# A change to a kernel

A Trainium2 kernel in raw Bass. Each change is traced through the code before it is run; then its result is given, and at the end why.

## The inputs

From the reference program:

~~~python
kernel_name = 'mk_hybrid_d1_jaxref_r8_d2a28d'
~~~

The reference program's inputs, by name, type and shape:

~~~text
L0_attn_a_x: float32 [32, 256, 128]
L0_attn_a_W_qkv: float32 [384, 128]
L0_attn_a_b_qkv: float32 [384]
L0_attn_a_W_out: float32 [128, 128]
L0_attn_a_b_out: float32 [128]
L0_attn_b_Wq: float32 [128, 128]
L0_attn_b_Wk: float32 [128, 128]
L0_attn_b_Wv: float32 [128, 128]
L0_attn_b_Wp: float32 [128, 128]
L0_attn_b_pos_emb_k: float32 [256, 8]
L0_ffn_gate_w: float32 [32, 128]
L0_ffn_gate_bias: float32 [32]
L0_ffn_w_gate: float32 [32, 64, 128]
L0_ffn_w_up: float32 [32, 64, 128]
L0_ffn_w_down: float32 [32, 128, 64]
L0_ffn_sh_gate: float32 [128, 128]
L0_ffn_sh_up: float32 [128, 128]
L0_ffn_sh_down: float32 [128, 128]
~~~

## The kernel

This version passes the check below. Parts that the changes do not touch are left out, as marked.

~~~python
import concourse.bass as bass
from concourse import mybir
from contextlib import ExitStack
BATCH, T, D = 32, 256, 128
P = 128
HALVES = T // P
H = 16
HD = D // H
TOPK = int(T * 0.3)
NE, NI = 32, 64
EB = NE * NI // P
NBLK = EB + 1
NG, GSZ = 8, NE // 8
REL = 128
# ... lines 15 to 17 left out
J = 8
# ... lines 19 to 27 left out
class Own:
    def __init__(self, eng, sem):
        self.eng, self.sem, self.n = eng, sem, 0
    def mark(self, ins):
        ins.then_inc(self.sem, 1)
        self.n += 1
        return self.n
    def need(self, n):
        self.eng.wait_ge(self.sem, n)
    def link(self, ins):
        self.need(self.mark(ins))
    def end(self):
# ... lines 40 to 42 left out
        self.eng.sem_clear(self.sem)
        self.n = 0
def build(nc, x, W_qkv, b_qkv, W_out, b_out, Wq, Wk, Wv, Wp, pos, gate_w, gate_bias,
# ... lines 46 to 50 left out
    AX = mybir.AxisListType.X
    ctx = ExitStack()
    with ctx:
        def sb(name, shape, dt=f32):
            return ctx.enter_context(nc.sbuf_tensor(name, shape, dt))
        def sem(name):
            return ctx.enter_context(nc.semaphore(name))
        bank = [ctx.enter_context(nc.psum_tensor(f"bank{i}", [P, 512], f32)) for i in range(8)]
        misc = bank[6:8]
        xres = sb("xres", [P, BATCH * HALVES, D])
# ... lines 61 to 68 left out
        bo = sb("bo", [P, D])
# ... lines 70 to 79 left out
        gbias = sb("gbias", [P, NE])
# ... lines 81 to 83 left out
        half_pow = sb("half_pow", [P, HALVES])
        eps_t = sb("eps_t", [P, HALVES])
        stats = sb("stats", [P, HALVES, 6])
        mv = sb("mv", [P, HALVES, 2])
        vareps = sb("vareps", [P, HALVES])
        rstd = sb("rstd", [P, HALVES])
        xn = sb("xn", [P, HALVES, D])
        xT = sb("xT", [P, T])
# ... lines 92 to 101 left out
        GT = 16
        NB4 = 4
        actx = ctx.enter_context(ExitStack())
        def ab(name, shape, dt=f32):
            return actx.enter_context(nc.sbuf_tensor(name, shape, dt))
        SS = ab("SS", [P, NB4, GT, T])
        spare = SS[:, 2:4, :, :].rearrange("p a t k -> p (a t k)")
        stage = spare[:, 0:3 * EB * P].rearrange("p (w k c) -> p w k c", w=3, k=EB)
        pext = spare[0:HD, 3 * EB * P:3 * EB * P + 2 * T + J]
        WGROUPS = 3 * EB // 4
        sctx = ctx.enter_context(ExitStack())
        def sb_setup(name, shape):
            return sctx.enter_context(nc.sbuf_tensor(name, shape, f32))
        nat = sb_setup("nat", [P, 11, P])
        gnat = sb_setup("gnat", [NE, D])
        pnat = sb_setup("pnat", [P, 2, HD])
        s_ones = sem("s_ones")
        s_const = sem("s_const")
# ... lines 120 to 125 stand in the diff
        s_trc = sem("s_trc")
        s_rep = sem("s_rep")
        s_pext = sem("s_pext")
        s_px = sem("s_px")
        s_setv = sem("s_setv")
        b_egd = b_qkv.rearrange("(w r e g d) -> w e g d r", w=3, r=2, e=2, g=4)
        x_dram = x.rearrange("b (h p) d -> p (b h) d", p=P)
        out_dram = out.rearrange("b (h p) d -> p (b h) d", p=P)
# ... lines 134 to 144 stand in the diff
                    for g in range(4):
                        row = PAD32 * g + PAD16 * e
                        sp.dma_start(bqs[row:row + HD, :, e], b_egd[0, e, g], allow_slow_non_contiguous=True).then_inc(s_w, 16)
# ... lines 148 to 162 stand in the diff
                    pool.memset(ident[:, :], 0.0), pool.memset(mask_h16[:, :], 1.0),
                    pool.memset(half_pow[:, :], -0.5), pool.memset(eps_t[:, :], EPS),
                ]
                one[-1].then_inc(s_ones, 1)
                pool.wait_ge(s_ones, 1)
                pool.affine_select(out=ident[:, :], in_=ident[:, :], compare_op=ALU.not_equal, fill=1.0, base=0,
                                   pattern=[[-1, P]], channel_multiplier=1)
                pool.affine_select(out=mask_h16[:, :], in_=mask_h16[:, :], compare_op=ALU.is_ge, fill=0.0, base=0,
                                   pattern=[[-HD, H]], channel_multiplier=1).then_inc(s_ones, 1)
                pool.wait_ge(s_ones, 2)
                pool.affine_select(out=mask_h16[:, :], in_=mask_h16[:, :], compare_op=ALU.is_ge, fill=0.0, base=HD - 1,
                                   pattern=[[HD, H]], channel_multiplier=-1).then_inc(s_const, 1)
# ... lines 175 to 181 stand in the diff
                        last.then_inc(s_tr, 1)
                nc.tensor.transpose(bank[5][:, 0:NE], gnat[:, :], ident[0:NE, 0:NE])
                for k in range(2):
                    last = nc.tensor.transpose(bank[4][0:HD, 64 + k * P:64 + (k + 1) * P], pnat[:, k, :], ident[:, :])
# ... lines 186 to 191 stand in the diff
            @block.vector
            def _(dve):
                own = Own(dve, sem("set_own"))
                nc.vector.memset(bqs[:, :, :], 0.0).then_inc(s_setv, 1)
                nc.vector.memset(wksT[:, :, :], 0.0)
                own.link(nc.vector.memset(wqsT[:, :, :], 0.0))
                NJ = 11
                def put(n, src):
# ... lines 200 to 219 left out
                mid = T - J + (J - 1) - REL
# ... lines 221 to 224 left out
                nc.vector.tensor_copy(pext[:, mid + 2 * REL:], pext[:, mid + 2 * REL - 1:mid + 2 * REL].to_broadcast([HD, tail])).then_inc(s_pext, 1)
# ... lines 226 to 230 left out
        def norm_dve(dve, own, b, s):
            rows = xres[:, bass.ds(b * HALVES, HALVES), :]
# ... lines 233 to 237 left out
            n.then_inc(s["mv"], 1)
            dve.wait_ge(s["rstd"], b + 1)
# ... lines 240 to 242 left out
            n.then_inc(s["xn"], 1)
        def norm_pool(pool, own, b, s):
            pool.wait_ge(s["mv"], b + 1)
            own.link(pool.tensor_tensor(vareps[:, :], mv[:, :, 1], eps_t[:, :], ALU.add))
            pool.tensor_tensor(rstd[:, :], vareps[:, :], half_pow[:, :], ALU.pow).then_inc(s["rstd"], 1)
            own.end()
        def sems(tag, names):
            return {n: sem(f"{tag}_{n}") for n in names.split()}
# ... lines 251 to 272 left out
        mxs = ab("mxs", [P, NB4, GT])
        acc = ab("acc", [P, 3, NB4, GT])
        nt = ab("nt", [P, 2, GT])
        tmp = ab("tmp", [P, GT])
        shift = ab("shift", [P, GT])
        hi_t = ab("hi_t", [P, 2, GT])
        kk = ab("kk", [P, 2, GT])
        osum = ab("osum", [P, 2, T])
        rinv8 = ab("rinv8", [P, HALVES, 8])
        zt = ab("zt", [P, 2, T])
# ... lines 283 to 293 stand in the diff
        ones128 = ab("ones128", [P, 1])
# ... lines 295 to 301 stand in the diff
        PT = bank[3:5]
        O = bank[5]
        o_all = O[:, 0:HALVES * H * VW].rearrange("p (n w) -> p n w", w=VW)
        def runs(t, lag=0, n=GROUPS):
            return not isinstance(t, int) or 0 <= t - lag < n
        def first(t, n):
            return isinstance(t, int) and t == n
        def wait(eng, sm, v):
            if not (isinstance(v, int) and v <= 0):
                eng.wait_ge(sm, v)
        M0, M1 = misc
        USES = ({"xT": -1, "q0": -1, "q1": -1, "k": -1, "qn": -1, "qtok": -1, "oT": 2, "mom": -1, "v": -1},
                {"n0": 2, "f0": 1, "ktok": -1, "gram": -1, "n1": 2, "f1": 1, "y": 2})
        def before(m, b, what):
            order = USES[m]
            first = sum(lag == -1 for lag in order.values())
# ... lines 318 to 335 left out
        def m0_before(b, what):
            return before(0, b, what)
# ... lines 338 to 347 left out
            with eng.Fori(*BODY) as i:
                for u in range(4):
                    step(i * 4 + u, i * 2 + u // 2, u)
            for i in (BODY[1], BODY[1] + 1):
                for u in range(4):
                    if 4 * i + u <= GROUPS + 3:
                        step(4 * i + u, 2 * i + u // 2, u)
        with nc.Block() as block:
# ... lines 356 to 365 stand in the diff
                                                half_p[:, :].rearrange("p (i h) -> p i h", i=HALVES), ALU.pow))
                    pool.tensor_scalar(kap[:, par, :, :], sig[:, par, :, :], 1.0 / (T ** 0.5 * T * DENS), None, ALU.mult)
                    own.link(pool.tensor_scalar(nt0[:, par, :, :], sig[:, par, :, :], -Z0 / T ** 0.5, None, ALU.mult))
                    pool.sem_inc(s["u0"], 2)
                def biased_rows(n):
                    wait(pool, s["m0c"], n + 1)
                    pool.sem_inc(s["pgate"], 1)
                    pool.tensor_tensor(qtok[:, :, :], qtok[:, :, :], bq[:, :].unsqueeze(1).to_broadcast([P, HALVES, D]), ALU.add).then_inc(s["qrows"], 1)
                front(0)
                pool.memset(half_p[:, :], 0.5)
                pool.memset(ones128[:, :], 1.0)
                pool.memset(mask_bd[:, :, :], 1.0).then_inc(s["ini"], 1)
                pool.wait_ge(s["ini"], 1)
                pool.affine_select(out=mask_bd[:, :, :], in_=mask_bd[:, :, :], compare_op=ALU.is_ge, fill=0.0, base=0,
                                   pattern=[[-HD, H], [0, HD]], channel_multiplier=1).then_inc(s["ini"], 1)
                pool.iota(iota[:, :, :], [[0, GT], [1, 15]], base=1, channel_multiplier=0,
                          allow_small_or_imprecise_dtypes=True)
                pool.wait_ge(s["ini"], 2)
                pool.affine_select(out=mask_bd[:, :, :], in_=mask_bd[:, :, :], compare_op=ALU.is_ge, fill=0.0, base=HD - 1,
# ... lines 385 to 390 stand in the diff
                    bb = t // 2 if isinstance(t, int) else b
                    ahead = not isinstance(bb, int) or 0 <= bb < BATCH - 1
                    def move(k, done, prev, out):
                        wait(pool, s["signs"], signs(t, ("c1", "c2")[k]))
                        kp = kap[:, par, 8 * (u % 2):8 * (u % 2) + 8, :].rearrange("p h i -> p (h i)")
                        pool.sem_inc(s["pgate"], 1)
                        own.link(pool.tensor_scalar(shift[:, :], acc[:, k, u, :], float(T - 2 * TARGET), -0.5 * GAIN[k], ALU.add, ALU.mult))
                        own.link(pool.tensor_tensor(shift[:, :], shift[:, :], kp, ALU.mult))
                        pool.tensor_tensor(out, prev, shift[:, :], ALU.add).then_inc(s[done], 1)
                        pool.wait_ge(s[done], t + 1)
                    def xrow2(b):
                        if isinstance(b, int):
                            return xres[:, b * HALVES:(b + 1) * HALVES, :]
                        return xres[:, bass.ds(b * HALVES, HALVES), :]
                    def outsiders(lag, heads):
                        if not runs(t, lag):
                            return
                        for h in heads:
                            wait(pool, s["pused"], 8 * (t - lag) + h - 3)
                            pool.sem_inc(s["pgate"], 1)
                            for i in range(HALVES):
                                c = 2 * h + i
                                last = pool.tensor_scalar(gone[:, h % 4, i, :], SS[:, (u - lag) % 4, c, :], mid[:, (u - lag) % 4, 0, c:c + 1], 0.0,
                                                          ALU.subtract, ALU.min)
# ... lines 415 to 425 stand in the diff
                    if runs(t):
                        move(0, "u1", nt0[:, par, 8 * (u % 2):8 * (u % 2) + 8, :].rearrange("p h i -> p (h i)"), nt[:, 0, :])
                    if not even and ahead:
                        biased_rows(m0_before(bb, "qtok"))
                    if runs(t, 2):
                        wait(pool, s["okay"], t - 1)
                    outsiders(2, (0, 1))
# ... lines 433 to 435 left out
                    if not even and ahead:
                        guess(bb + 1, (par + 1) % 2)
                    outsiders(2, (4, 5))
                    if even and runs(bb, 0, BATCH):
                        wait(pool, s["m0c"], m0_before(bb - 1, "v") + 1)
                        wait(pool, s["pv"], 4 * (t - 2))
                        pool.sem_inc(s["pgate"], 1)
                        pool.tensor_tensor(vaug4[:, par, :, :, 0:HD],
                                           vraw[:, :, :].rearrange("p (t h) d -> p t h d", t=HALVES),
                                           bv[:, :].rearrange("p (h d) -> p h d", d=HD).unsqueeze(1).to_broadcast([P, HALVES, H, HD]),
                                           ALU.add).then_inc(s["vput"], 1)
                        wait(pool, s["xn"], bb + 1)
                        pool.sem_inc(s["pgate"], 1)
                        rows = xrow2(bb)
                        pool.tensor_tensor(rows, rows, bo[:, :].unsqueeze(1).to_broadcast([P, HALVES, D]), ALU.add).then_inc(s["biased"], 1)
                    if u == 3:
                        own.end()
# ... lines 453 to 458 stand in the diff
                    sp.dma_start(px[HD * n:HD * n + HD, :], pext[:, J - 1 - j:J - 1 - j + T + (A - 1) * J]).then_inc(s_px, 16)
                def step(t, b, u):
                    par = u // 2 % 2
                    if not runs(t):
                        return
                    wait(sp, s["evac"], GT * t + GT)
                    sp.sem_inc(s["spgate"], 1)
                    wait(sp, s["pused"], 8 * (t - 3))
                    sp.sem_inc(s["spgate"], 1)
                    sp.dma_start(max_rows, mxs[:, u, :]).then_inc(s["copied"], 16)
                    sp.dma_start(q4x[:, u, :, :], q4[:, par, 2 * (u % 2):2 * (u % 2) + 2, :]).then_inc(s["copied"], 16)
                    sp.dma_start(k4x[:, u, :], k4[:, par, u % 2, :]).then_inc(s["copied"], 16)
                    wait(sp, s["copied"], COPIED * (t + 1))
                    sp.sem_inc(s["spgate"], 1)
                    rows = max_rows.rearrange("q (e g i) -> e g i q", e=2, i=HALVES)
                    for e in range(2):
                        sp.dma_start(q4x[HD + PAD16 * e:P:PAD32, u, e, :].rearrange("g (i q) -> g i q", i=HALVES), rows[e],
                                     allow_slow_non_contiguous=True).then_inc(s["turned"], 16)
                    wait(sp, s["turned"], TURNED * (t + 1))
                    sp.sem_inc(s["spgate"], 1)
                schedule(sp, step)
            @block.tensor
            def _(pe):
                def use0(n):
                    wait(pe, s["m0c"], n)
                def use1(n):
                    wait(pe, s["m1c"], n)
                def turn_x(b, n):
                    pe.wait_ge(s["xn"], b + 1)
# ... lines 488 to 502 left out
                def queries(n):
                    use0(n)
                    nc.tensor.matmul(M0[:, 0:T], wqT_a[:, :], xT[:, :], start=True, stop=True).then_inc(s["m0"], 1)
# ... lines 506 to 529 left out
                wait(pe, s["m0c"], 5)
                k_rows(0)
                q_rows(5)
                pe.wait_ge(s["ini"], 3)
                moments(1)
                wait(pe, s["m1c"], 2)
                spreads(6)
                values(7)
                def rows(h):
                    return slice(PAD32 * (h % 4), PAD32 * (h % 4 + 1))
                def free_bank(t, h):
                    wait(pe, s["evac"], GT * t + (-2, 0)[h] if h < 2 else GT * t + 2 * h - 4)
# ... lines 542 to 554 left out
                def step(t, b, u):
                    even = u % 2 == 0
                    bb = t // 2 if isinstance(t, int) else b
                    front = not isinstance(bb, int) or 0 <= bb < BATCH - 1
                    def judged():
                        wait(pe, s["failed"], t - 1)
                        use1(m1_before(bb, "f0" if even else "f1"))
                        nc.tensor.matmul(M1[0:1, 0:GT + 1], ones128[:, :], fail[:, :], start=True, stop=True).then_inc(s["m1"], 1)
# ... lines 563 to 565 left out
                    def remove(h, k):
# ... lines 567 to 569 left out
                        if k == HALVES - 1:
                            last.then_inc(s["pused"], 1)
                    def weigh(g, v, h):
                        if not runs(g):
                            return
                        wait(pe, s["pt"], 8 * g + h + 2)
                        if h == 0:
                            wait(pe, s["oc"], g)
                            wait(pe, s["vput"], bb - 1 if even else bb)
# ... lines 579 to 583 left out
                        last.then_inc(s["pv"], 1)
                    def turn_weights(groups):
                        for n in groups:
                            pe.wait_ge(s_stage, 48)
                            wait(pe, s["wtc"], n - 1)
                            for k in range(4):
                                last = nc.tensor.transpose(PT[n % 2][:, k * P:(k + 1) * P], stage[:, n // 4, 4 * (n % 4) + k, :], ident[:, :])
                            last.then_inc(s["wt"], 1)
                    def turn_sums():
                        wait(pe, s["oc"], t - 3)
# ... lines 594 to 598 left out
                    def turn_o():
                        pe.wait_ge(s["on"], 2 * (bb - 1))
# ... lines 601 to 604 left out
                    def project_o():
                        wait(pe, s["m0c"], m0_before(bb, "oT") + 1)
# ... lines 607 to 611 left out
                    if first(t, 1):
                        pe.wait_ge(s["wtc"], WGROUPS)
                    for d in range(4):
# ... lines 615 to 624 left out
                        if d == 2 and front:
                            if even:
                                project(1, m0_before(bb, "q1"))
                            else:
                                wait(pe, s["m1c"], m1_before(bb, "gram") + 1)
                                spreads(m0_before(bb, "mom"))
                        if runs(g):
                            wait(pe, s["turned"], TURNED * (g + 1))
                            wait(pe, s["pt"], 8 * g + a)
# ... lines 634 to 662 left out
                        if d == 3:
                            if even and front:
                                wait(pe, s["m0c"], m0_before(bb, "k") + 1)
# ... lines 666 to 674 left out
            def _(act):
                own = Own(act, s["aown"])
                def take_x(n):
# ... lines 678 to 680 left out
                    nc.scalar.activation(xTc[:, :], xT[:, :], ACT.Identity, bias=xsum[:, 1:2]).then_inc(s["m0c"], 1)
                def take_q(m, b, par, n):
                    wait(act, s["m0"], n + 1)
                    wait(act, s["copied"], COPIED * 2 * (b - 1))
# ... lines 685 to 689 left out
                    last.then_inc(s["m0c"], 1)
                def take_v(b, n):
                    wait(act, s["m0"], n + 1)
                    wait(act, s["vput"], b)
                    nc.scalar.copy(vraw[:, :, :].rearrange("p n d -> p (n d)"), M0[:, 0:T]).then_inc(s["m0c"], 1)
                def take_qn(n):
                    wait(act, s["m0"], n + 1)
                    nc.scalar.activation(qnat[:, :], M0[:, 0:T], ACT.Identity, bias=bnat[:, 0:1]).then_inc(s["m0c"], 1)
                def take_k(n):
                    wait(act, s["m1"], n + 1)
                    nc.scalar.copy(ktok[:, :, :].rearrange("p i d -> p (i d)"), M1[:, 0:T]).then_inc(s["m1c"], 1)
                def take_qr(n):
                    wait(act, s["m0"], n + 1)
                    nc.scalar.copy(qtok[:, :, :].rearrange("p i d -> p (i d)"), M0[:, 0:T]).then_inc(s["m0c"], 1)
# ... lines 704 to 711 left out
                def exponentials(g, h):
                    if not runs(g):
                        return
                    wait(act, s["pused"], 8 * g + h + 1)
                    wait(act, s["pv"], 4 * g + h // 2 - 1)
                    nc.scalar.activation(pT[:, h % 4, :, :].rearrange("p t i -> p (t i)"), PT[h % 2][:, :], ACT.Exp,
                                         scale=SCALE_A).then_inc(s["pt"], 1)
                def step(t, b, u):
                    par, even = u // 2 % 2, u % 2 == 0
                    bb = t // 2 if isinstance(t, int) else b
                    front = not isinstance(bb, int) or 0 <= bb < BATCH - 1
                    def count(tt, k, uu, bias, ready, done, part=range(GT)):
                        if part[0] == 0:
                            wait(act, s[ready], tt + 1)
                        for c in part:
                            wait(act, s["signs"], signs(t, done, c) - 1)
                            nc.scalar.activation(junk[:, c % 2, :], SS[:, uu % 4, c, :], ACT.Sign, bias=bias(c),
                                                 accum_out=acc[:, k, uu % 4, c:c + 1]).then_inc(s["signs"], 1)
# ... lines 730 to 733 left out
                    for h in range(9):
# ... lines 735 to 738 left out
                        if h == 4 and runs(t, 2):
                            f1 = m1_before(bb, "f0" if even else "f1")
                            wait(act, s["m1"], f1 + 1)
                            nc.scalar.copy(flags[:, :], M1[0:1, 0:GT + 1]).then_inc(s["m1c"], 1)
                        if runs(t):
                            k, j = h // 3, h % 3
                            ready, done, bias = PASS[k]
                            if h == 0:
                                wait(act, s["evac"], GT * t + GT)
# ... lines 748 to 759 left out
                        if not even and h == 4 and runs(bb, 2, BATCH):
                            wait(act, s["m0"], m0_before(bb, "oT") + 1)
                            nc.scalar.copy(oT[:, :], M0[:, 0:T]).then_inc(s["m0c"], 1)
                        if not even and front and h == 8:
                            take_v(bb + 1, m0_before(bb, "v"))
                        if h == 8 and runs(t, 3):
                            wait(act, s["pv"], 4 * (t - 2))
                            nc.scalar.copy(osum[:, :, :].rearrange("p c i -> p (c i)"), O[:, :]).then_inc(s["oc"], 1)
# ... lines 768 to 771 left out
            def _(dve):
                own = Own(dve, s["own"])
                V = nc.vector
                def statistics(b):
                    for h in range(HALVES):
                        n = own.mark(V.bn_stats(stats[:, h, :], xrow(b, h)))
                    own.need(n)
                    for h in range(HALVES):
                        n = V.bn_aggr(mv[:, h, :], stats[:, h, :])
                    n.then_inc(s["mv"], 1)
                def xrow(b, h):
# ... lines 783 to 793 stand in the diff
                def take_mom(b, n):
                    wait(dve, s["m0"], n + 1)
                    dve.sem_inc(s["gate"], 1)
                    wait(dve, s["qrows"], b + 1)
                    V.tensor_tensor(prod[:, :, :].rearrange("p n d -> p (n d)"), M0[:, 0:T], qtok[:, :, :].rearrange("p i d -> p (i d)"),
                                    ALU.mult).then_inc(s["m0c"], 1)
                    wait(dve, s["m0c"], n + 1)
                    own.link(V.tensor_reduce(var[:, :], prod[:, :, :], AX, ALU.add))
# ... lines 802 to 808 stand in the diff
                own.link(V.memset(va[:, :, HD:VW], 1.0))
                dve.wait_ge(s["ini"], 3)
                take_g(1)
                take_mom(0, 6)
                own.end()
                def step(t, b, u):
                    par, even = u // 2 % 2, u % 2 == 0
                    bb = t // 2 if isinstance(t, int) else b
                    front = not isinstance(bb, int) or 0 <= bb < BATCH - 1
                    tail = runs(bb, 2, BATCH)
                    z1 = (u + 3) % 4
                    z2 = (u + 2) % 4
                    def evac(h):
                        if not runs(t, -1):
                            return
                        if h % HALF == 0 and runs(t, 3):
                            wait(dve, s["out"], 8 * (t - 3) + h + HALF)
                            dve.sem_inc(s["gate"], 1)
                        wait(dve, s["scores"], 8 * (t + 1) + h + 1)
                        for i in range(HALVES):
                            c = 2 * h + i
                            V.tensor_scalar(SS[:, (u + 1) % 4, c, :], S[h % 3][:, i * T:(i + 1) * T], 1.0, -3.0e38, ALU.mult, ALU.max,
                                            accum_out=mxs[:, (u + 1) % 4, c:c + 1]).then_inc(s["evac"], 1)
                    def largest(lag, p, between):
# ... lines 833 to 843 left out
                        for i in range(2):
                            own.need(n - 1 + i)
                            m = own.mark(V.max(L[:, y, 2 * p + i, 0:8], zt[:, i, :]))
                        next(between, None)
                        for i in range(2):
                            own.need(m - 1 + i)
                            n = own.mark(V.match_replace(zt[:, i, :], L[:, y, 2 * p + i, 0:8], zt[:, i, :], GONE))
                        next(between, None)
                        for i in range(2):
                            own.need(n - 1 + i)
                            m = own.mark(V.max(L[:, y, 2 * p + i, 8:16], zt[:, i, :]))
                        next(between, None)
                    def picks():
# ... lines 857 to 884 stand in the diff
                        sums = M1[:, :].rearrange("p (i h w) -> p i h w", i=HALVES, h=8)
                        own.link(V.reciprocal(rinv8[:, :, :], sums[:, :, :, HD]))
                        q = 8 * (u % 2)
                        V.tensor_tensor(onrm[:, :, :].rearrange("p i (h d) -> p i h d", d=HD)[:, :, q:q + 8, :], sums[:, :, :, 0:HD],
                                        rinv8[:, :, :].unsqueeze(3).to_broadcast([P, HALVES, 8, HD]), ALU.mult).then_inc(s["m1c"], 1)
                        wait(dve, s["m1c"], n1 + 1)
                        dve.sem_inc(s["on"], 1)
                    def checked():
                        if runs(t, 2):
                            check_flags()
                        yield
                    def check_flags():
                        n1 = m1_before(bb, "f0" if even else "f1")
                        wait(dve, s["m1c"], n1 + 1)
                        dve.sem_inc(s["gate"], 1)
                        redo(dve, V, z2)
                        dve.sem_inc(s["okay"], 1)
                    def take_weights(groups):
                        for n in groups:
                            dve.wait_ge(s["wt"], n + 1)
                            V.tensor_copy((wgT, wuT, wdT)[n // 4][:, 4 * (n % 4):4 * (n % 4 + 1), :].rearrange("p k c -> p (k c)"),
                                          PT[n % 2][:, :]).then_inc(s["wtc"], 1)
                    if first(t, 2):
                        dve.wait_ge(s_xr, 48)
                        dve.wait_ge(s_px, 16 * 2 * J)
                    if even and front:
                        statistics(bb + 1)
                    chosen = picks()
                    for h in range(8):
                        evac(h)
# ... lines 915 to 921 stand in the diff
                            next(chosen, None)
                        if h == 1 and runs(t, 1):
                            wait(dve, s["upper"], t)
                            dve.sem_inc(s["gate"], 1)
                        if h == 2 and runs(t, 4):
                            normalise()
                        if front and not even:
                            if h == 1:
                                take_g(m1_before(bb, "gram"))
                            if h == 5:
                                take_mom(bb + 1, m0_before(bb, "mom"))
                        if h == 7 and not even and tail:
# ... lines 934 to 949 stand in the diff
                def redo(dve, V, z):
                    slow = Own(dve, s["slow"])
                    any_failed = dve.value_load(flags[0:1, GT:GT + 1], min_val=0, max_val=P * GT)
                    with dve.If(any_failed > 0):
                        with dve.Fori(0, GT) as c:
                            failed = dve.value_load(flags[0:1, bass.ds(c, 1)], min_val=0, max_val=P)
                            with dve.If(failed > 0):
                                slow.n = 0
                                src = SS[:, z, bass.ds(c, 1), :].rearrange("p a t -> p (a t)")
                                w = work[:, :]
                                slow.link(V.tensor_copy(w, src))
# ... lines 961 to 969 left out
                                dve.sem_clear(s["slow"])
# ... lines 971 to 973 left out
        def xrow(b, h):
            if isinstance(b, int):
                return xres[:, b * HALVES + h, :]
            return xres[:, bass.ds(b * HALVES + h, 1), :].rearrange("p a d -> p (a d)")
        def wait(eng, sm, v):
            if not (isinstance(v, int) and v <= 0):
                eng.wait_ge(sm, v)
        def experts(tag):
# ... lines 982 to 1004 left out
            s = sems(tag, "mv rstd xn m mc gu th gm hid lg comb yused own pown gate shw cb0 cb1 cb2 cb3")
# ... lines 1006 to 1028 left out
            with nc.Block() as block:
                @block.gpsimd
                def _(pool):
                    own = Own(pool, s["pown"])
                    def deviation(b):
                        pool.wait_ge(s["mv"], b + 1)
                        own.link(pool.tensor_tensor(vareps[:, :], mv[:, :, 1], eps_t[:, :], ALU.add))
                        pool.tensor_tensor(rstd[:, :], vareps[:, :], half_pow[:, :], ALU.pow).then_inc(s["rstd"], 1)
                    deviation(0)
                    own.end()
                    def batch(b, par, more):
                        for e in range(EB):
# ... lines 1041 to 1044 left out
                            pool.tensor_tensor(hid[:, e % NBUF, :], g_m[:, e % NBUF, :],
                                               cbs[:, par, e, :], ALU.mult).then_inc(s["hid"], 1)
# ... lines 1047 to 1050 left out
                def _(sp):
                    for b in range(BATCH):
# ... lines 1053 to 1057 left out
                        for c in range(EB // CHUNK):
                            for two in range(2):
                                k = slice(c * CHUNK, (c + 1) * CHUNK)
                                sp.dma_start(cbs[two * NI:(two + 1) * NI, b % 2, k, :],
                                             shares[b % 2].rearrange("(o k two) t -> two o k t", o=1, two=2)[two, :, k, :]
                                             .to_broadcast([NI, CHUNK, T])).then_inc(s[f"cb{c}"], 16)
                    for c in range(EB // CHUNK):
                        sp.wait_ge(s[f"cb{c}"], LANDED * BATCH)
                @block.tensor
                def _(pe):
# ... lines 1068 to 1072 left out
                    def turn_x(b, n):
                        pe.wait_ge(s["xn"], b + 1)
# ... lines 1075 to 1106 left out
                    def batch(b, par, more):
                        nxt = 1 - par
# ... lines 1109 to 1161 left out
                def _(dve):
# ... lines 1163 to 1165 left out
                    def statistics(b):
                        dve.sem_inc(s["gate"], 1)
# ... lines 1168 to 1172 left out
                        n.then_inc(s["mv"], 1)
                    def normed(b):
                        dve.wait_ge(s["rstd"], b + 1)
                        for h in range(HALVES):
                            n = V.tensor_scalar(xn[:, h, :], xrow(b, h), mv[:, h, 0:1], rstd[:, h:h + 1], ALU.subtract, ALU.mult)
                        n.then_inc(s["xn"], 1)
                    def router(b, n_rt):
# ... lines 1180 to 1184 left out
                        def share(h):
                            return V.scalar_tensor_tensor(comb[:, h, :], comb[:, h, :], GONE_BELOW, sg[:, h, :], ALU.is_le, ALU.mult,
                                                          accum_out=wsum[:, h:h + 1])
# ... lines 1188 to 1217 left out
                    def done():
                        own.need(own.n)
                        dve.sem_inc(s["comb"], 1)
# ... lines 1221 to 1231 left out
                    def batch(b, par, more):
                        steps = router(b + 1, use(b, "rt")) if more else []
                        at = 0
                        for e in range(NBLK):
# ... lines 1236 to 1253 left out
                            V.tensor_tensor(g_m[:, e % NBUF if e < EB else NBUF, :], g_s[:, e % 3, :], g[:, T:2 * T], ALU.mult).then_inc(s["gm"], 1)
# ... lines 1255 to 1266 left out
                    dve.wait_ge(s["yused"], BATCH)
# ... lines 1268 to 1290 left out
        s = sems("b", "mv rstd xn m mc q1 scw qd qz scores nmax exp pused pt pv oc on ini own pown gate turned")
        S = bank[0:4]
# ... lines 1293 to 1321 left out
        with nc.Block() as block:
            @block.gpsimd
            def _(pool):
                own = Own(pool, s["pown"])
                def deviation(b):
                    pool.wait_ge(s["mv"], b + 1)
                    own.link(pool.tensor_tensor(vareps[:, :], mv[:, :, 1], eps_t[:, :], ALU.add))
                    pool.tensor_tensor(rstd[:, :], vareps[:, :], half_pow[:, :], ALU.pow).then_inc(s["rstd"], 1)
                    own.end()
                def by_row(b, half):
# ... lines 1332 to 1335 left out
                    pool.tensor_tensor(q2[:, blocks, :, :], qrow[:, :, blocks].rearrange("p h a -> p a h").unsqueeze(3).to_broadcast([P, A // 2, HG, J]),
                                       mask_h8[:, :].unsqueeze(1).unsqueeze(1).to_broadcast([P, A // 2, HG, J]), ALU.mult).then_inc(s["qz"], 1)
# ... lines 1338 to 1348 left out
            def _(sp):
# ... lines 1350 to 1362 left out
                sp.wait_ge(s["qd"], LOADS * BATCH)
            @block.tensor
            def _(pe):
                def turn_x(b, n):
                    pe.wait_ge(s["xn"], b + 1)
# ... lines 1368 to 1380 left out
                def transposes(b, u):
                    pe.wait_ge(s["exp"], UNITS * b + u + 1)
                    wait(pe, s["pt"], UNITS * b + u - 1)
# ... lines 1384 to 1387 left out
                    last.then_inc(s["pused"], 1)
                def products(p, par):
                    pe.sem_inc(s["turned"], 1)
                    for i in range(2):
                        for kind in range(2):
                            for hg in range(2):
                                rows = slice(64 * hg, 64 * (hg + 1))
# ... lines 1395 to 1403 left out
                def weigh(b, par, g, k):
                    if k == 0:
                        pe.wait_ge(s["pt"], UNITS * b + 8 * g + 8)
                        wait(pe, s["oc"], 2 * b + g)
# ... lines 1408 to 1413 left out
                    if k == 2 * HH - 1:
                        last.then_inc(s["pv"], 1)
                def turn_sums(b, g, n):
                    pe.wait_ge(s["oc"], 2 * b + (g + 1))
# ... lines 1418 to 1421 left out
                def turn_o(b, n):
                    pe.wait_ge(s["on"], 2 * b + 2)
# ... lines 1424 to 1432 left out
                pe.wait_ge(s["ini"], 1)
# ... lines 1434 to 1485 left out
            def _(act):
# ... lines 1487 to 1501 left out
                def exponentials(b, u):
                    act.wait_ge(s["nmax"], UNITS * b + u + 1)
                    wait(act, s["pused"], UNITS * b + u - 3)
# ... lines 1505 to 1508 left out
                def copy_pt(b, u):
                    p, hg = u // 2, u % 2
                    g, r = p // PER, p % PER
                    act.wait_ge(s["pused"], UNITS * b + u + 1)
                    if r == 0 and hg == 0:
                        wait(act, s["pv"], 2 * b + (g - 1))
                    nc.scalar.copy(pTb[:, g, :, HG * hg:HG * (hg + 1), 4 * J * r:4 * J * (r + 1)],
                                   PT[u % 2][:, :].rearrange("p (t h r) -> p t h r", t=2, h=HG)).then_inc(s["pt"], 1)
# ... lines 1517 to 1550 left out
            def _(dve):
# ... lines 1552 to 1557 left out
                    dve.sem_inc(s["gate"], 1)
# ... lines 1559 to 1564 left out
                def normed(b):
                    dve.wait_ge(s["rstd"], b + 1)
                    for h in range(HALVES):
                        n = V.tensor_scalar(xn[:, h, :], xrow(b, h), mv[:, h, 0:1], rstd[:, h:h + 1], ALU.subtract, ALU.mult)
                    n.then_inc(s["xn"], 1)
# ... lines 1570 to 1582 left out
                    dve.sem_inc(s["on"], 1)
# ... lines 1584 to 1653 left out
~~~

## The check

Each version is built for the chip and then run in the instruction-level simulator with its race detector on. The run must end, and the outputs must be finite and agree with the reference within bounds. A version can fail by a data race, a semaphore race, a deadlock, NaN or inf, wrong values, a read of memory that it has not written, or a refusal by the build. The simulator fills memory that was never written with NaN and refuses most reads of bytes that still belong to an earlier tile. The race detector takes semaphore waits and drains, with what follows from them, as order. Queue order serves between TensorE's matmuls and transposes, except in the row-tile case below; on another engine it does not order a compute instruction's write after an earlier compute instruction's read, whatever the distance. It also counts as data races, when nothing orders them, two engines on one PSUM bank and 32-partition quadrant, reads included; two matmuls from different row tiles of one tiling mode into one bank and quadrant; and two Pool instructions in which different Q7 cores both read or both write the same 16 partitions, the cores being counted from each operand's start partition. A wait on an engine's compute instruction covers its earlier compute instructions. Most reads of SBUF or PSUM bytes last written under another tensor's name are refused, padding included.

## Change 1, to the kernel above

~~~diff
--- before.py
+++ after.py
@@ -120,6 +120,7 @@
         s_w = sem("s_w")
         s_x = sem("s_x")
         s_xr = sem("s_xr")
+        s_b = sem("s_b")
         s_stage = sem("s_stage")
         s_gw = sem("s_gw")
         s_tr = sem("s_tr")
@@ -134,11 +135,8 @@
         with nc.Block() as block:
             @block.sync
             def _(sp):
-                for i, w in enumerate((W_qkv[0:P, :], W_qkv[P:2 * P, :], W_qkv[2 * P:3 * P, :], W_out,
-                                       Wq, Wk, Wv, Wp, sh_gate, sh_up, sh_down)):
+                for i, w in enumerate((W_qkv[0:P, :], W_qkv[P:2 * P, :], W_qkv[2 * P:3 * P, :], W_out)):
                     sp.dma_start(nat[:, i, :], w).then_inc(s_w, 16)
-                sp.dma_start(gnat[:, :], gate_w).then_inc(s_w, 16)
-                sp.dma_start(pnat[:, :, :], pos.rearrange("(k p) d -> p k d", p=P)).then_inc(s_w, 16)
                 sp.dma_start(xres[:, 0:2 * HALVES, :], x_dram[:, 0:2 * HALVES, :]).then_inc(s_x, 16)
                 sp.wait_ge(s_setv, 1)
                 for e in range(2):
@@ -148,15 +146,6 @@
                 sp.dma_start(bnat[:, :], b_qkv[0:D].rearrange("(n a) -> n a", a=1), allow_slow_non_contiguous=True).then_inc(s_w, 16)
                 sp.dma_start(bq[:, :], b_qkv[0:D].rearrange("(a n) -> a n", a=1).to_broadcast([P, D])).then_inc(s_w, 16)
                 sp.dma_start(bv[:, :], b_qkv[2 * D:3 * D].rearrange("(a n) -> a n", a=1).to_broadcast([P, D])).then_inc(s_w, 16)
-                sp.dma_start(bo[:, :], b_out.rearrange("(a n) -> a n", a=1).to_broadcast([P, D])).then_inc(s_w, 16)
-                sp.dma_start(gbias[:, :], gate_bias.rearrange("(a n) -> a n", a=1).to_broadcast([P, NE])).then_inc(s_w, 16)
-                sp.dma_start(stage[:, 0], w_gate.rearrange("e i h -> (e i) h").rearrange("(k p) h -> p k h", p=P)).then_inc(s_stage, 16)
-                sp.dma_start(stage[:, 1], w_up.rearrange("e i h -> (e i) h").rearrange("(k p) h -> p k h", p=P)).then_inc(s_stage, 16)
-                sp.dma_start(stage[:, 2].rearrange("h k (e i) -> h (k e) i", e=2), w_down.rearrange("e h i -> h e i")).then_inc(s_stage, 16)
-                n = (BATCH - 2) * HALVES // 3
-                for c in range(3):
-                    k = slice(2 * HALVES + c * n, 2 * HALVES + (c + 1) * n)
-                    sp.dma_start(xres[:, k, :], x_dram[:, k, :]).then_inc(s_xr, 16)
             @block.gpsimd
             def _(pool):
                 one = [
@@ -175,7 +164,7 @@
             @block.tensor
             def _(pe):
                 pe.wait_ge(s_const, 1)
-                pe.wait_ge(s_w, 16 * 26)
+                pe.wait_ge(s_w, 16 * 24)
                 for n in range(11):
                     last = nc.tensor.transpose(bank[n // 4][:, (n % 4) * P:(n % 4 + 1) * P], nat[:, n, :], ident[:, :])
                     if n % 4 == 3 or n == 10:
@@ -186,6 +175,10 @@
                 last.then_inc(s_tr, 1)
             @block.scalar
             def _(act):
+                for i, w in enumerate((Wq, Wk, Wv, Wp, sh_gate, sh_up, sh_down)):
+                    nc.scalar.dma_start(nat[:, 4 + i, :], w).then_inc(s_w, 16)
+                nc.scalar.dma_start(gnat[:, :], gate_w).then_inc(s_w, 16)
+                nc.scalar.dma_start(pnat[:, :, :], pos.rearrange("(k p) d -> p k d", p=P)).then_inc(s_w, 16)
                 act.wait_ge(s_tr, 4)
                 nc.scalar.copy(gwT[:, :], bank[5][:, 0:NE]).then_inc(s_gw, 1)
                 act.wait_ge(s_gw, 1)
@@ -283,11 +276,10 @@
         vraw = ab("vraw", [P, HALVES * H, HD])
         L = ab("L", [P, 2, GT, 16])
         iota = ab("iota", [P, GT, 15])
-        oh = ab("oh", [P, GT, 15])
+        oh = ab("oh", [P, 2, GT, 15])
         pick = ab("pick", [P, 2, GT, 15])
         nxt = ab("nxt", [P, GT])
         mid = ab("mid", [P, NB4, 2, GT])
-        fine = ab("fine", [P, NB4, GT])
         fail = ab("fail", [P, GT + 1])
         flags = ab("flags", [1, GT + 1], mybir.dt.int32)
         junk = ab("junk", [P, 2, T], mybir.dt.bfloat16)
@@ -295,7 +287,7 @@
         half_p = ab("half_p", [P, HALVES * H])
         mask_bd = ab("mask_bd", [P, H, HD])
         s = sems("a", "mv rstd xn m0 m0c m1 m1c var sig scores evac signs u0 u1 u2 thr failed flag okay "
-                      "copied turned biased qrows spgate out pused pt pv on own aown pown slow oc gate pgate upper vput ini wt wtc")
+                      "copied turned biased qrows spgate out pused pt pv on own aown pown slow oc gate pgate upper vput ini wt wtc hot picked")
         max_rows = nc.dram_tensor("max_rows", (P, GT), f32, kind="Internal").ap()
         COPIED, TURNED = 48, 32
         S = bank[0:3]
@@ -356,10 +348,18 @@
             @block.gpsimd
             def _(pool):
                 own = Own(pool, s["pown"])
+                def xpair(b):
+                    if isinstance(b, int):
+                        return xres[:, b * HALVES:(b + 1) * HALVES, :]
+                    return xres[:, bass.ds(b * HALVES, HALVES), :]
                 def front(b):
                     pool.wait_ge(s["mv"], b + 1)
                     own.link(pool.tensor_tensor(vareps[:, :], mv[:, :, 1], eps_t[:, :], ALU.add))
-                    pool.tensor_tensor(rstd[:, :], vareps[:, :], half_pow[:, :], ALU.pow).then_inc(s["rstd"], 1)
+                    own.link(pool.tensor_tensor(rstd[:, :], vareps[:, :], half_pow[:, :], ALU.pow))
+                    wait(pool, s["m0c"], 0 if isinstance(b, int) and b == 0 else m0_before(b - 1, "xT"))
+                    pool.sem_inc(s["pgate"], 1)
+                    own.link(pool.tensor_tensor(xn[:, :, :], xpair(b), mv[:, :, 0:1].to_broadcast([P, HALVES, D]), ALU.subtract))
+                    pool.tensor_tensor(xn[:, :, :], xn[:, :, :], rstd[:, :].unsqueeze(2).to_broadcast([P, HALVES, D]), ALU.mult).then_inc(s["xn"], 1)
                 def guess(b, par):
                     pool.wait_ge(s["var"], b + 1)
                     own.link(pool.tensor_tensor(sig[:, par, :, :].rearrange("p h i -> p i h"), var[:, :].rearrange("p (i h) -> p i h", i=HALVES),
@@ -385,6 +385,7 @@
                                    pattern=[[HD, H], [0, HD]], channel_multiplier=-1).then_inc(s["ini"], 1)
                 biased_rows(5)
                 guess(0, 0)
+                pool.wait_ge(s_b, 32)
                 own.end()
                 def step(t, b, u):
                     par, even = u // 2 % 2, u % 2 == 0
@@ -415,11 +416,14 @@
                             last.then_inc(s["out"], 1)
                     if runs(t, 1):
                         wait(pool, s["signs"], signs(t - 1, "c3"))
-                        wait(pool, s["failed"], t - 2)
+                        wait(pool, s["picked"], t - 2)
                         pool.sem_inc(s["pgate"], 1)
                         own.mark(pool.tensor_scalar(hi_t[:, u % 2, :], nt[:, 1, :], -1.0, None, ALU.mult))
                         own.link(pool.tensor_scalar(kk[:, u % 2, :], acc[:, 2, (u + 3) % 4, :], -0.5, float(TOPK - T // 2), ALU.mult, ALU.add))
                         pool.sem_inc(s["upper"], 1)
+                        own.link(pool.tensor_tensor(oh[:, u % 2, :, :], iota[:, :, :], kk[:, u % 2, :].unsqueeze(2).to_broadcast([P, GT, 15]),
+                                                    ALU.subtract))
+                        pool.tensor_scalar(oh[:, u % 2, :, :], oh[:, u % 2, :, :], 0.0, None, ALU.is_equal).then_inc(s["hot"], 1)
                     if even and ahead:
                         front(bb + 1)
                     outsiders(3, (6, 7))
@@ -453,6 +457,16 @@
                 schedule(pool, step)
             @block.sync
             def _(sp):
+                sp.dma_start(bo[:, :], b_out.rearrange("(a n) -> a n", a=1).to_broadcast([P, D])).then_inc(s_b, 16)
+                sp.dma_start(gbias[:, :], gate_bias.rearrange("(a n) -> a n", a=1).to_broadcast([P, NE])).then_inc(s_b, 16)
+                sp.dma_start(stage[:, 0], w_gate.rearrange("e i h -> (e i) h").rearrange("(k p) h -> p k h", p=P)).then_inc(s_stage, 16)
+                sp.dma_start(stage[:, 1], w_up.rearrange("e i h -> (e i) h").rearrange("(k p) h -> p k h", p=P)).then_inc(s_stage, 16)
+                sp.dma_start(stage[:, 2].rearrange("h k (e i) -> h (k e) i", e=2), w_down.rearrange("e h i -> h e i")).then_inc(s_stage, 16)
+                n = (BATCH - 2) * HALVES // 3
+                for c in range(3):
+                    k = slice(2 * HALVES + c * n, 2 * HALVES + (c + 1) * n)
+                    sp.dma_start(xres[:, k, :], x_dram[:, k, :]).then_inc(s_xr, 16)
+                sp.wait_ge(s_b, 32)
                 sp.wait_ge(s_pext, 1)
                 for n in range(2 * J):
                     j = n % J
@@ -783,11 +797,6 @@
                     if isinstance(b, int):
                         return xres[:, b * HALVES + h, :]
                     return xres[:, bass.ds(b * HALVES + h, 1), :].rearrange("p a d -> p (a d)")
-                def normed(b):
-                    dve.wait_ge(s["rstd"], b + 1)
-                    for h in range(HALVES):
-                        n = V.tensor_scalar(xn[:, h, :], xrow(b, h), mv[:, h, 0:1], rstd[:, h:h + 1], ALU.subtract, ALU.mult)
-                    n.then_inc(s["xn"], 1)
                 def take_g(n):
                     wait(dve, s["m1"], n + 1)
                     V.tensor_tensor(gram[:, :], M1[:, 0:P], mask_bd[:, :, :].rearrange("p h d -> p (h d)"), ALU.mult).then_inc(s["m1c"], 1)
@@ -802,7 +811,6 @@
                     V.tensor_scalar(var[:, :], var[:, :], 0.0, None, ALU.max).then_inc(s["var"], 1)
                 dve.wait_ge(s_x, 16)
                 statistics(0)
-                normed(0)
                 own.link(V.tensor_scalar(steep[:, :], ident[:, :], STEEP, None, ALU.mult))
                 va = vaug4[:, :, :, :, :].rearrange("p a t h w -> p (a t h) w")
                 own.link(V.memset(va, 0.0))
@@ -857,28 +865,23 @@
                         if not runs(t, 2):
                             return
                         y = (u + 1) % 2
-                        hot = own.mark(V.tensor_tensor(oh[:, :, :], iota[:, :, :], kk[:, y, :].unsqueeze(2).to_broadcast([P, GT, 15]), ALU.is_equal))
-                        yield
-                        own.need(own.n)
-                        first = own.mark(V.tensor_tensor(pick[:, 0, :, :], oh[:, :, :], L[:, y, :, 0:15], ALU.mult))
-                        second = own.mark(V.tensor_tensor(pick[:, 1, :, :], oh[:, :, :], L[:, y, :, 1:16], ALU.mult))
-                        above = own.mark(V.tensor_tensor(fine[:, z2, :], L[:, y, :, 0], hi_t[:, y, :], ALU.is_lt))
+                        wait(dve, s["hot"], t - 1)
+                        if own.n:
+                            own.need(own.n)
+                        first = own.mark(V.tensor_tensor(pick[:, 0, :, :], oh[:, y, :, :], L[:, y, :, 0:15], ALU.mult))
+                        second = own.mark(V.tensor_tensor(pick[:, 1, :, :], oh[:, y, :, :], L[:, y, :, 1:16], ALU.mult))
+                        level = own.mark(V.tensor_tensor(tmp[:, :], L[:, y, :, 0], hi_t[:, y, :], ALU.is_ge))
                         yield
                         own.need(second)
-                        both = own.mark(V.tensor_reduce(mid[:, z2, :, :].rearrange("p a t -> p (a t)"),
-                                                        pick[:, :, :, :].rearrange("p a t j -> p (a t) j"), AX, ALU.add))
+                        V.tensor_reduce(mid[:, z2, :, :].rearrange("p a t -> p (a t)"),
+                                        pick[:, :, :, :].rearrange("p a t j -> p (a t) j"), AX, ALU.add).then_inc(s["picked"], 1)
                         yield
-                        own.need(both)
-                        apart = own.mark(V.tensor_tensor(nxt[:, :], mid[:, z2, 1, :], mid[:, z2, 0, :], ALU.is_lt))
+                        wait(dve, s["picked"], t - 1)
+                        dve.sem_inc(s["gate"], 1)
+                        apart = own.mark(V.scalar_tensor_tensor(nxt[:, :], mid[:, z2, 1, :], 1.0e-6, mid[:, z2, 0, :], ALU.max, ALU.is_ge))
                         yield
                         own.need(apart)
-                        positive = own.mark(V.scalar_tensor_tensor(tmp[:, :], mid[:, z2, 0, :], 1.0e-6, nxt[:, :], ALU.is_gt, ALU.mult))
-                        yield
-                        own.need(positive)
-                        both = own.mark(V.tensor_tensor(fine[:, z2, :], fine[:, z2, :], tmp[:, :], ALU.mult))
-                        yield
-                        own.need(both)
-                        V.tensor_scalar(fail[:, 0:GT], fine[:, z2, :], 0.0, 0.0, ALU.is_equal, ALU.add, accum_out=fail[:, GT:GT + 1]).then_inc(s["failed"], 1)
+                        V.scalar_tensor_tensor(fail[:, 0:GT], nxt[:, :], 0.0, tmp[:, :], ALU.add, ALU.max, accum_out=fail[:, GT:GT + 1]).then_inc(s["failed"], 1)
                     def normalise():
                         n1 = m1_before(bb, "n0" if even else "n1")
                         wait(dve, s["m1"], n1 + 1)
@@ -915,7 +918,6 @@
                         if first(t, 0):
                             take_weights(range(WGROUPS * h // 8, WGROUPS * (h + 1) // 8))
                         if h == 0:
-                            next(chosen, None)
                             largest(2, 7, iter(()))
                             next(chosen, None)
                         if h == 1:
@@ -934,16 +936,13 @@
                             wait(dve, s["m1"], m1_before(bb, "y") + 1)
                             dve.sem_inc(s["gate"], 1)
                             wait(dve, s["biased"], bb - 1)
-                            for i in range(HALVES):
-                                n = V.tensor_tensor(xrow(bb - 2, i), xrow(bb - 2, i), M1[:, i * P:(i + 1) * P], ALU.add)
-                            n.then_inc(s["m1c"], 1)
+                            rows = xres[:, (bb - 2) * HALVES:(bb - 1) * HALVES, :] if isinstance(bb, int) else xres[:, bass.ds((bb - 2) * HALVES, HALVES), :]
+                            V.tensor_tensor(rows, rows, M1[:, 0:T].rearrange("p (i d) -> p i d", i=HALVES), ALU.add).then_inc(s["m1c"], 1)
                         if h >= 1:
                             largest(1, h - 1, chosen if h <= 2 else checked() if h == 4 else iter(()))
                         if h == 2:
                             for _ in chosen:
                                 pass
-                        if h == 1 and even and front:
-                            normed(bb + 1)
                     if u == 3:
                         dve.sem_inc(s["gate"], 1)
                         own.end()
~~~

### Trace

1. The diff, hunk by hunk.
- New semaphore `s_b`.
- Setup SP keeps four `nat` loads, x batches 0 and 1, and the q/v biases. The loads of `bo`, `gbias`, `stage` and the rest of `xres` leave.
- PE waits `16 * 24` instead of `16 * 26`. The Act queue gets seven `nat` loads, `gnat` and `pnat`.
- `oh` gains a dimension of 2, `fine` goes, and semaphores `hot` and `picked` appear.
- Pool's `front` now writes `xn`. Pool waits `s_b`, and Pool computes the one-hot `oh` and increments `hot`.
- Main-block SP issues the moved loads.
- DVE loses `normed`, gets shorter `picks`, and does the tail add in one instruction.

2. Setup counts. SP: 4 + 8 (`bqs`, 2×4) + 3 (`bnat`, `bq`, `bv`) = 15. Act: 7 + 1 + 1 = 9. The sum is 24 DMAs, matching `16 * 24`. The wait is for the full total, so only all of the completions meet it, although two queues feed it. Act writes `nat[:, 4 + i]` for 4..10, and SP writes 0..3, so all 11 are written. The Act DMAs precede `act.wait_ge(s_tr, 4)`, so no cycle arises. Other `s_w` waits, if any, would stand in left-out lines.

3. Are the moved loads ordered before their readers?
- `stage`: PE's `turn_weights` has `pe.wait_ge(s_stage, 48)`, three DMAs of 16.
- `stage` lies in SS slots 2 and 3, elements 0..6143 of `spare`, and `pext` occupies 6144..6663, so the two are disjoint. Slot 2 is first evacuated at t=1 and waits on PE scores, which follow PE's `turn_weights` transposes. Slot 3 comes at t=2, after `dve.wait_ge(s_px, 16 * 2 * J)`.
- `bo`: Pool's only printed read is in `step`, after `pool.wait_ge(s_b, 32)`.
- `gbias` belongs to a later block, and SP waits `s_b` 32 in this one.

4. `xres` from batch 2: n = 60/3 = 20, three chunks covering indices 4..63. The first reader is `statistics(2)` at t=2, after `dve.wait_ge(s_xr, 48)`. The new Pool reader `xpair(2)` runs in `front(2)` at t=2 after `mv` ≥ 3, which that same `statistics(2)` posts. The chain DMA → DVE → `mv` → Pool holds.

5. Does Pool overwrite `xn` while PE still transposes the previous batch? `front(b)` waits `m0c` ≥ `m0_before(b - 1, "xT")`, the count of M0 uses before batch b's own xT. For b=1: xT 0, q0 1, q1 2, k 3, qn 4, qtok 5, mom 6, v 7, hence 8. That covers use 0, in which PE read `xn` and Act copied it out. The write is ordered after the read.

6. Can that wait deadlock? At t=0 it needs uses 0..7. Pool's contributions, `front(0)`, `biased_rows(5)` and `guess(0, 0)`, precede `step`. At t=2 it needs v(1), taken by Act at t=1, h=8; `take_v` wants `vput` ≥ 1, which Pool posts at t=0. In general v(bb) is taken in step t−1, and `vput` for bb−1 comes from step t−2. Just before `front`, Pool already waits for `signs(t - 1, "c3")`, so Act is near the end of step t−1 anyway. What is left is PE's values matmul of step t−1. It would hang only if PE there needed heads 6 and 7 of group t−3, which Pool makes after `front`. PE's mapping of d to heads is left out. The printed `weigh` wait (`bb - 1 if even else bb`) fits lag 3, and nothing printed shows such a need.

7. Removing `normed` drops DVE's `rstd` wait. May `bn_aggr` of batch b+1 now overwrite `mv` while Pool subtracts for batch b? DVE reaches `statistics(bb + 1)` after `take_mom(bb, …)`, which waits on an M0 matmul. PE issued that matmul after `pe.wait_ge(s["xn"], b + 1)`, and `xn` is posted after Pool's linked subtract. The overwrite cannot come early.

8. Inside `front`, `vareps`, `rstd` and the subtract are each linked, so each Pool read-after-write has a wait. `mv[:, :, 0:1]` broadcast to [128, 2, 128] and `rstd` unsqueezed are SBUF operands, legal for Pool. `biased` waits `xn` ≥ bb+1 before it changes `xres`, so Pool's read of those rows comes first.

9. One-hot slots. Pool at step t writes `oh[:, u % 2]` for group t−1; DVE at t+1 reads y = (u+2)%2 = u%2. `hot` has t−1 increments after Pool's step t−1, and DVE at step t waits t−1; t=2 waits 1, posted at t=1. The last group, GROUPS−1, is written at t=GROUPS and read at GROUPS+1.

10. Slot reuse: Pool at t waits `picked` ≥ t−2, meaning group t−3's reduce, the previous user of that slot. The two multiplies and `level`, reading `oh` and `hi_t`, were issued on DVE before that reduce, and a wait covers earlier instructions of that engine. `kk` has no printed DVE reader left. `iota` was written long before, and later linked Pool instructions cover it.

11. DVE `picks` now starts after `largest(2, 7, …)`, and `own.need(own.n)` covers pair 7's L. `tmp`, `nxt` and `pick` are rewritten one step later: is the earlier fail instruction, which posts only `failed`, covered? `own.n` belongs to a later `largest` instruction, so waiting on it covers the earlier reads too. The `mid` read is guarded by `wait(dve, s["picked"], t - 1)`, and `nxt` by `own.need(apart)`; `own.need(apart)` covers `level` as well.

12. Logic. The old pass was L0 < hi, mid1 < mid0, mid0 > 1e-6. The new fail is L0 ≥ hi, or max(mid1, 1e-6) ≥ mid0, which is its exact complement. Does `accum_out` with op1 `ALU.max` still serve? Whether it sums or takes a maximum, the column is nonzero exactly when a flag is set, and at most 16 per partition, inside `max_val=P * GT`.

13. The tail add takes one SBUF and one PSUM input in matching [128, 2, 128] shapes and posts `m1c` once, as before. SBUF changes by +960 − 256 bytes per partition; the total cannot be formed.

14. Weighing: no fault was found. The riskiest new access is Pool's write of `xn`, closed by the `m0_before(b - 1, "xT")` wait; the residue is the unseen PE order of step 6 and left-out uses of `fine` or `kk`. The forecast is that the version passes.

Verdict before the run: it passes the check (chance of passing: 80 in 100).

### Result

The version passed the check. It also gave the right result on a Trainium2 chip.

## Why change 1 passed

A near version failed with a data race:

~~~text
RaceCondition: Single-core race (core 0)
READ(bo) without proper synchronization with prior op WRITE(bo) that updates s_b to 16, but this READ only waited on s_b >= 0. The prior op is SDMA packets on HWDGE queue of SP (qSPDynamicHW) engines 0,1,2,3,4,5,6,7,8,9,10,11,12,13,14,15 (#16 on engine 0).
Prior Instruction I-1269 :  SP DMACopy out=[dt.float32@bo_set:[[128, 128], [1, 128]]] in=[dt.float32@in_L0_attn_a_b_out_dram_set:[[0, 128], [1, 128]]] queue=qSPDynamicHW mode=Copy oob_is_err=True cce_op=AluOpType.bypass single_packet=False ant_dge_precooked=True  update:S[s_b]+=16
[cut]
~~~

From that version to this one:

~~~diff
--- before.py
+++ after.py
@@ -386,4 +386,5 @@
                 biased_rows(5)
                 guess(0, 0)
+                pool.wait_ge(s_b, 32)
                 own.end()
                 def step(t, b, u):
~~~

The weak place is `bo`. This change moves its load out of the setup block, where it was counted in `s_w` and PE waited `16 * 26`, into the main block on SP's queue, beside the Pool code that reads it. Pool's add, `pool.tensor_tensor(rows, rows, bo[:, :]...)`, already runs at t=0.

The waits printed just before it, on `m0c`, `pv` and `xn`, follow x, the q, k and v work and Pool's own normalisation; none follows from the `bo` DMA. SP does execute `sp.wait_ge(s_b, 32)`, but that holds SP. The printed paths onward lead through `s_px` to DVE at `first(t, 2)`, and through `copied` and `turned` to Act and PE; by the message, none of them ordered the read.

`pool.wait_ge(s_b, 32)` before `step` closes this. Two DMAs, `bo` and `gbias`, each add 16, so 32 is met only when both have landed in full.

The near version lacks exactly that line. Its message names the write, SP's DMACopy I-1269 into `bo_set`, which updates `s_b` to 16, and a READ of `bo` that "only waited on s_b >= 0". The reading instruction is cut from the message; it is likely Pool's bias add, the only printed read of `bo` in that block. The deciding rule, that a DMA's data counts as landed only at its full semaphore increment, is in the Trainium skill's DMA page.

The trace in hindsight. The forecast was right. Step 3 decided it: it places Pool's printed read of `bo` "after `pool.wait_ge(s_b, 32)`", the one line the near version lacks. Step 14 ranked the write of `xn` as riskiest; the near run shows how `bo` breaks, while removal of the `xn` wait is not run.

Recounted: 15 + 9 = 24 DMAs on `s_w`; three of 16 on `s_stage`; 8 M0 uses before batch 1's `xT`; +960 and −256 bytes.

Step 6 rested on PE's left-out order of heads, step 5 on the left-out body of `before`, and step 12 left the accumulator's operation open. For the simulator the pass shows no deadlock and no race there, and values within bounds; it does not show which operation the accumulator used. The right result on the chip is reported separately.

To carry over. When a DMA load moves from a setup block into the block that uses its data, check that each engine reading the data has a wait, direct or through another engine, for the load's full count before its first read; a wait on the issuing queue alone does not hold the reader.
